# Separate arrival semaphore for the constant squares, within the set-up phase shared by the engines of a pre-LayerNorm retention and sign-weight FFN kernel

A Trainium2 kernel in raw Bass, reviewed for correctness before it was run.

## The reference

~~~python
import numpy as np
import jax
import jax.numpy as jnp
def _softmax(x, axis=-1):
    return jax.nn.softmax(x, axis=axis)
def _gelu(x):
    return jax.nn.gelu(x, approximate=True)
def _silu(x):
    return jax.nn.silu(x)
def _sigmoid(x):
    return jax.nn.sigmoid(x)
def _layernorm(x, axis=-1, eps=1e-05):
    m = jnp.mean(x, axis=axis, keepdims=True)
    v = jnp.var(x, axis=axis, keepdims=True)
    return (x - m) / jnp.sqrt(v + eps)
def _scatter_add(tgt, idx, src, axis=0):
    return tgt.at[idx].add(src)
def _segment_sum(src, seg, n):
    return jax.ops.segment_sum(src, seg, n)
kernel_name = 'mk_seq_preln_d1_jaxref_r4_8678d0'
def setup_inputs(seed: int=0):
    np.random.seed(seed)
    _w = jnp.asarray
    def _L0_attn_setup():
        import math
        import jax, jax.numpy as jnp
        import numpy as np
        N_HEADS = 8
        EPS = 1e-05
        key = jax.random.key(seed)
        ks = jax.random.split(key, 5)
        B, L, D = (4, 512, 256)
        w_scale = 0.02
        return {'x': jax.random.normal(ks[0], (B, L, D), dtype=jnp.float32), 'Wq': jax.random.normal(ks[1], (D, D), dtype=jnp.float32) * w_scale, 'Wk': jax.random.normal(ks[2], (D, D), dtype=jnp.float32) * w_scale, 'Wv': jax.random.normal(ks[3], (D, D), dtype=jnp.float32) * w_scale, 'Wo': jax.random.normal(ks[4], (D, D), dtype=jnp.float32) * w_scale, 'gn_weight': jnp.ones((D,), dtype=jnp.float32), 'gn_bias': jnp.zeros((D,), dtype=jnp.float32)}
    _L0_attn_in = _L0_attn_setup()
    def _L0_ffn_setup():
        import jax, jax.numpy as jnp
        import numpy as np
        MAX_VAL = 100.0
        key = jax.random.key(seed)
        k1, k2, k3 = jax.random.split(key, 3)
        B, S, D_IN, D_OUT = (4, 2048, 256, 256)
        x = jax.random.normal(k1, (B, S, D_IN), dtype=jnp.float32)
        weights = jax.random.normal(k2, (D_OUT, D_IN), dtype=jnp.float32)
        scale = jnp.ones((D_OUT,), dtype=jnp.float32)
        bias = jax.random.normal(k3, (D_OUT,), dtype=jnp.float32)
        return {'x': x, 'weights': weights, 'scale': scale, 'bias': bias}
    _L0_ffn_in = _L0_ffn_setup()
    _d = {'L0_attn_x': _L0_attn_in['x'], 'L0_attn_Wq': _L0_attn_in['Wq'], 'L0_attn_Wk': _L0_attn_in['Wk'], 'L0_attn_Wv': _L0_attn_in['Wv'], 'L0_attn_Wo': _L0_attn_in['Wo'], 'L0_attn_gn_weight': _L0_attn_in['gn_weight'], 'L0_attn_gn_bias': _L0_attn_in['gn_bias'], 'L0_ffn_weights': _L0_ffn_in['weights'], 'L0_ffn_scale': _L0_ffn_in['scale'], 'L0_ffn_bias': _L0_ffn_in['bias']}
    _x0 = _d['L0_attn_x']
    _d['L0_attn_x'] = jax.random.normal(jax.random.fold_in(jax.random.key(seed), 1), (8, 512, 256), dtype=_x0.dtype)
    del _x0
    return _d
def reference(L0_attn_x, L0_attn_Wq, L0_attn_Wk, L0_attn_Wv, L0_attn_Wo, L0_attn_gn_weight, L0_attn_gn_bias, L0_ffn_weights, L0_ffn_scale, L0_ffn_bias):
    def _L0_attn_ref(x, Wq, Wk, Wv, Wo, gn_weight, gn_bias):
        import math
        import jax, jax.numpy as jnp
        import numpy as np
        N_HEADS = 8
        EPS = 1e-05
        B, L, D = x.shape
        H = N_HEADS
        dh = D // H
        gammas = 1.0 - jnp.exp(jnp.linspace(math.log(1.0 / 32.0), math.log(1.0 / 512.0), H)).astype(x.dtype)
        def proj(W):
            return (x @ W.T).reshape(B, L, H, dh).transpose(1, 0, 2, 3)
        qT, kT, vT = (proj(Wq), proj(Wk), proj(Wv))
        g = gammas[None, :, None, None]
        def step(S, qkv_t):
            q_t, k_t, v_t = qkv_t
            S = g * S + k_t[..., :, None] * v_t[..., None, :]
            y_t = jnp.einsum('bhde,bhd->bhe', S, q_t)
            return (S, y_t)
        S0 = jnp.zeros((B, H, dh, dh), dtype=x.dtype)
        _, ys = jax.lax.scan(step, S0, (qT, kT, vT))
        out = ys.transpose(1, 0, 2, 3)
        mean = out.mean(axis=(1, 3), keepdims=True)
        var = out.var(axis=(1, 3), keepdims=True)
        out = (out - mean) * jax.lax.rsqrt(var + EPS)
        out = out.reshape(B, L, D) * gn_weight + gn_bias
        return out @ Wo.T
    def _L0_ffn_ref(x, weights, scale, bias):
        import jax, jax.numpy as jnp
        import numpy as np
        MAX_VAL = 100.0
        w = (weights >= 0.0).astype(x.dtype) * 2.0 - 1.0
        y = jnp.einsum('bsi,oi->bso', x, w)
        y = y * scale + bias
        y = jnp.clip(y, -MAX_VAL, MAX_VAL)
        return y
    x = L0_attn_x
    x = x + _L0_attn_ref(_layernorm(x, axis=-1), L0_attn_Wq, L0_attn_Wk, L0_attn_Wv, L0_attn_Wo, L0_attn_gn_weight, L0_attn_gn_bias)
    x = x + _L0_ffn_ref(_layernorm(x, axis=-1), L0_ffn_weights, L0_ffn_scale, L0_ffn_bias)
    return x
_drawn_inputs = setup_inputs
def setup_inputs(seed=0):
    import zlib
    import numpy as np
    out = dict(_drawn_inputs(seed))
    spreads = {'L0_attn_gn_weight': (1.0, 0.2),
     'L0_attn_gn_bias': (0.0, 0.298),
     'L0_ffn_scale': (1.0, 0.2)}
    factors = {}
    for name, (base, spread) in spreads.items():
        noise = np.random.default_rng([zlib.crc32(name.encode()), seed]).standard_normal(out[name].shape)
        drawn = base * np.exp(spread * noise) if base else spread * noise
        out[name] = jnp.asarray(drawn.astype(out[name].dtype))
    for name, factor in factors.items():
        out[name] = (out[name] * factor).astype(out[name].dtype)
    return out
~~~

## The kernel before

This version failed with a semaphore race:

~~~text
SemaphoreRace: DVE (I-1163) waits for semaphore $100 w_in >= 16, which can be met by SP (I-54) (incremented it to 16) and also by SP (I-61) (incremented it to 96): on hardware the wait may pass after either.
~~~

~~~python
from contextlib import ExitStack
import numpy as np
import concourse.bass as bass
from concourse import mybir
F32 = mybir.dt.float32
F16 = mybir.dt.float16
ALU = mybir.AluOpType
ACT = mybir.ActivationFunctionType
P = 128
B = 8
L = 512
D = 256
H = 8
DH = D // H
KC = D // P
HG = P // DH
NT = L // P
EPS = 1e-5
MAX_VAL = 100.0
class Seq:
    def __init__(self, offset, turn=None):
        self.offset, self.turn = offset, turn
        self.parity = offset % 2
    def __add__(self, k):
        return Seq(self.offset + k, self.turn)
    def count(self, each, more=0):
        fixed = self.offset * each + more
        return fixed if self.turn is None else self.turn * (2 * each) + fixed
    def same_parity_count(self, each, more=0):
        fixed = self.offset // 2 * each + more
        return fixed if self.turn is None else self.turn * each + fixed
    def is_(self, n):
        return self.turn is None and self.offset == n
def build(nc, x, wq_n, wk_n, wv_n, wo_t, ffn_t, columns, decay_q, decay_k, squares, out):
    x_v = x.rearrange("b (j p) c -> b p j c", p=P)
    out_v = out.rearrange("b (j p) c -> b p j c", p=P)
    halves = lambda w: w.rearrange("(k p) n -> p k n", p=P)
    with ExitStack() as ctx:
        def sb(name, shape, dt=F32):
            return ctx.enter_context(nc.sbuf_tensor(name, shape, dt))
        def sem(name):
            return ctx.enter_context(nc.semaphore(name))
        wn = [sb(f"wn{m}", [P, KC, D]) for m in range(3)]
        rowmax = sb("rowmax", [P, 3, KC])
        rowinv = sb("rowinv", [P, 3, KC])
        unscale = sb("unscale", [P, 3, KC])
        unscale_v2 = sb("unscale_v2", [P, KC])
        wscaled = [sb(f"wscaled{m}", [P, KC, D]) for m in range(3)]
        w16 = [sb(f"w16_{m}", [P, 2, KC, D], F16) for m in range(3)]
        w16T = [sb(f"w16T_{m}", [P, 2, KC, D], F16) for m in range(3)]
        ident16 = sb("ident16", [P, P], F16)
        wo = sb("wo", [P, KC, D])
        woscaled = sb("woscaled", [P, KC, D])
        wo16 = sb("wo16", [P, 2, KC, D], F16)
        reach = sb("reach", [P, 4])
        reach_all = sb("reach_all", [P, 2])
        reach_inv = sb("reach_inv", [P, 2])
        gn_abs = sb("gn_abs", [P, 2, KC])
        gn_cols = sb("gn_cols", [P, 2, KC])
        out_scale = sb("out_scale", [P, 1])
        wf = sb("wf", [P, KC, D])
        wpos = sb("wpos", [P, KC, D])
        wsign = sb("wsign", [P, KC, D], F16)
        cols = sb("cols", [P, 4, KC])
        dq = sb("dq", [P, KC, L])
        dk = sb("dk", [P, KC, L])
        sq = sb("sq", [P, 4, P])
        ident, causal, same_head, head_avg = (sq[:, n, :] for n in range(4))
        neg_half = sb("neg_half", [P, NT])
        dve_gate, pool_gate = sb("dve_gate", [P, 1]), sb("pool_gate", [P, 1])
        xs = [sb(f"xs{p}", [P, NT, D]) for p in range(2)]
        st1 = sb("st1", [P, NT, 6])
        mv1 = sb("mv1", [P, NT, 2])
        nm1 = sb("nm1", [P, NT])
        ve1 = sb("ve1", [P, NT])
        rs1 = sb("rs1", [P, NT])
        xn = sb("xn", [P, NT, D])
        xh = sb("xh", [P, KC, L], F16)
        xl = sb("xl", [P, KC, L], F16)
        qT = sb("qT", [P, KC, L])
        kT = sb("kT", [P, KC, L])
        ktok = sb("ktok", [P, NT, D])
        v = sb("v", [P, NT, D])
        probs = [sb(f"probs{p}", [P, HG, P]) for p in range(2)]
        state = [sb(f"state{p}", [P, KC, P]) for p in range(2)]
        gst = sb("gst", [P, KC, 6])
        gmv = sb("gmv", [P, KC, 2])
        gm = sb("gm", [P, KC])
        gv = sb("gv", [P, KC])
        gmean = sb("gmean", [P, KC])
        ga = sb("ga", [P, KC])
        gdev = sb("gdev", [P, KC])
        gdev2 = sb("gdev2", [P, KC])
        gz = sb("gz", [P, KC])
        gve = sb("gve", [P, KC])
        grs = sb("grs", [P, KC])
        gscale = sb("gscale", [P, KC])
        gms = sb("gms", [P, KC])
        gbias = sb("gbias", [P, KC])
        yn = sb("yn", [P, KC, L])
        yh = sb("yh", [P, KC, L], F16)
        yl = sb("yl", [P, KC, L], F16)
        x1 = [sb(f"x1_{p}", [P, NT, D]) for p in range(2)]
        st2 = sb("st2", [P, NT, 6])
        mv2 = sb("mv2", [P, NT, 2])
        nm2 = sb("nm2", [P, NT])
        ve2 = sb("ve2", [P, NT])
        rs2 = sb("rs2", [P, NT])
        nb2 = sb("nb2", [P, NT])
        xn2 = sb("xn2", [P, NT, D])
        hi = sb("hi", [P, KC, L], F16)
        lo = sb("lo", [P, KC, L], F16)
        fT = sb("fT", [P, KC, L])
        clipped = sb("clipped", [P, NT, D])
        res = [sb(f"res{p}", [P, NT, D]) for p in range(2)]
        ps = ctx.enter_context(nc.psum_tensor("ps", [P, 8, 512], F32))
        Y, STATE, MISC = 4, 6, 7
        w_in = sem("w_in")
        x_in = [sem(f"x_in{p}") for p in range(2)]
        stored = [sem(f"stored{p}") for p in range(2)]
        weight_in = [sem(f"weight_in{m}") for m in range(3)]
        set_up, w16_ok, wT_ps, wT_sb = sem("set_up"), sem("w16_ok"), sem("wT_ps"), sem("wT_sb")
        reach_ok, reach_max, wo_ok = sem("reach_ok"), sem("reach_max"), sem("wo_ok")
        xnT_ps, q_ps, k_ps, v_ps = sem("xnT_ps"), sem("q_ps"), sem("k_ps"), sem("v_ps")
        gn_ps, wo_ps, ktok_ps = sem("gn_ps"), sem("wo_ps"), sem("ktok_ps")
        scores_ps = sem("scores_ps")
        state_ps = sem("state_ps")
        y_ps = sem("y_ps")
        xn2T_ps, ffn_ps, back_ps = sem("xn2T_ps"), sem("ffn_ps"), sem("back_ps")
        aggr1, ln1_st = sem("aggr1"), sem("ln1_st")
        q_sb, k_sb = sem("q_sb"), sem("k_sb")
        gn_st = sem("gn_st")
        x1_sb = sem("x1_sb")
        aggr2, ln2_st = sem("aggr2"), sem("ln2_st")
        masked = sem("masked")
        state_sb = sem("state_sb")
        xl_sb, yh_sb, yl_sb = sem("xl_sb"), sem("yh_sb"), sem("yl_sb")
        lo_sb, clip_sb = sem("lo_sb"), sem("clip_sb")
        xh_sb, v_sb, yn_sb, ktok_sb = sem("xh_sb"), sem("v_sb"), sem("yn_sb"), sem("ktok_sb")
        hi_sb, fT_sb = sem("hi_sb"), sem("fT_sb")
        const_ok, x_copied = sem("const_ok"), sem("x_copied")
        rs1_ok, xn_ok, grs_ok, rs2_ok, nb2_ok, xn2_ok, res_ok = (
            sem(n) for n in ("rs1_ok", "xn_ok", "grs_ok", "rs2_ok", "nb2_ok", "xn2_ok", "res_ok"))
        xn2b_ok = sem("xn2b_ok")
        UNITS = NT * KC
        GN_STEPS = 16
        UNIT = 1024.0
        FITS = 2.0 ** 14
        FREE = 1
        N_W = 6 * 16
        def steps(eng, step):
            step(Seq(0), True)
            with eng.Fori(0, (B - 2) // 2) as r:
                odd = Seq(1, r)
                step(odd, True)
                step(odd + 1, True)
            step(Seq(B - 1), True, last=True)
            step(Seq(B), False, last=True)
        block = ctx.enter_context(nc.Block())
        @block.sync
        def _(sp):
            def load_x(s):
                if not s.is_(1):
                    sp.wait_ge(xn_ok, (s + -1).count(1))
                    sp.wait_ge(x_copied, (s + -1).count(1))
                sp.dma_start(xs[s.parity][:, :, :], x_v[s.count(1)]).then_inc(x_in[s.parity], 16)
            sp.dma_start(xs[0][:, :, :], x_v[0]).then_inc(x_in[0], 16)
            rows = lambda w: w.rearrange("(g p) n -> p g n", p=P)
            sp.dma_start(wn[0][:, :, :], rows(wq_n)).then_inc(weight_in[0], 16)
            sp.dma_start(sq[:, :, :], squares.rearrange("n p m -> p n m")).then_inc(w_in, 16)
            sp.dma_start(wn[1][:, :, :], rows(wk_n)).then_inc(weight_in[1], 16)
            sp.dma_start(wn[2][:, :, :], rows(wv_n)).then_inc(weight_in[2], 16)
            for sbuf, dram in ((dq, halves(decay_q)), (dk, halves(decay_k)), (cols, columns),
                               (wo, halves(wo_t)), (wf, halves(ffn_t))):
                sp.dma_start(sbuf[:, :, :], dram).then_inc(w_in, 16)
            sp.dma_start(xs[1][:, :, :], x_v[1]).then_inc(x_in[1], 16)
            def step(cur, has_cur, last=False):
                is_first = cur.is_(0)
                if is_first:
                    return
                prev = cur + -1
                if not last:
                    load_x(cur + 1)
                sp.wait_ge(res_ok, prev.count(1, 1 + FREE))
                sp.dma_start(out_v[prev.count(1)], res[prev.parity][:, :, :]).then_inc(stored[prev.parity], 16)
            steps(sp, step)
            for p in range(2):
                sp.wait_ge(stored[p], 16 * (B // 2) + FREE)
        @block.tensor
        def _(pe):
            def xn_transposes(s, kc):
                if kc == 0:
                    pe.wait_ge(xn_ok, s.count(1, 1))
                for j in range(NT):
                    mm = pe.transpose(ps[:, MISC, j * P:(j + 1) * P], xn[:, j, kc * P:(kc + 1) * P], ident)
                mm.then_inc(xnT_ps, 1)
            PARTS = ((0, 0), (0, 1), (1, 0))
            def project_qk(s, m, bank, done, g):
                n = 0
                for pw, px in PARTS:
                    for kc in range(KC):
                        mm = pe.matmul(ps[:, bank + g, :], w16T[m][:, pw, kc, g * P:(g + 1) * P],
                                       (xh, xl)[px][:, kc, :], start=(n == 0), stop=(n == 3 * KC - 1))
                        n += 1
                mm.then_inc(done, 1)
            def project_v(s, half):
                bank = (MISC, STATE)[half]
                for j in range(2):
                    t, n = 2 * half + j, 0
                    for px, pw in PARTS:
                        for kc in range(KC):
                            mm = pe.matmul(ps[:, bank, j * D:(j + 1) * D], (xh, xl)[px][:, kc, t * P:(t + 1) * P],
                                           w16T[2][:, pw, kc, :], start=(n == 0), stop=(n == 3 * KC - 1))
                            n += 1
                mm.then_inc(v_ps, 1)
            def out_projection(s, half):
                for j in range(2):
                    t, n = 2 * half + j, 0
                    for py, pw in PARTS:
                        for kc in range(KC):
                            mm = pe.matmul(ps[:, Y + half, j * D:(j + 1) * D], (yh, yl)[py][:, kc, t * P:(t + 1) * P],
                                           wo16[:, pw, kc, :], start=(n == 0), stop=(n == 3 * KC - 1))
                            n += 1
                mm.then_inc(wo_ps, 1)
            def k_transposes(s, half):
                for j in range(2):
                    c = 2 * half + j
                    for g in range(KC):
                        mm = pe.transpose(ps[:, 2 + half, j * D + g * P:j * D + (g + 1) * P],
                                          kT[:, g, c * P:(c + 1) * P], ident)
                mm.then_inc(ktok_ps, 1)
            def scores(s, u):
                c, g = divmod(u, KC)
                for h in range(HG):
                    rows = slice(h * DH, (h + 1) * DH)
                    mm = pe.matmul(ps[:, h, 0:P], kT[rows, g, c * P:(c + 1) * P], qT[rows, g, c * P:(c + 1) * P],
                                   start=True, stop=True)
                mm.then_inc(scores_ps, 1)
            def update_state(s, c):
                if c == 0:
                    pe.wait_ge(v_sb, s.count(2, 2))
                else:
                    pe.wait_ge(state_sb, s.count(3, c))
                for g in range(KC):
                    mm = pe.matmul(ps[:, STATE, g * P:(g + 1) * P], ktok[:, c, g * P:(g + 1) * P],
                                   v[:, c, g * P:(g + 1) * P], start=(c == 0 and g == 0), stop=(c == NT - 2),
                                   skip_group_check=True)
                mm.then_inc(state_ps, 1)
            def outputs(s, u):
                c, g = divmod(u, KC)
                ys = ps[:, Y + g, c * P:(c + 1) * P]
                if c:
                    if g == 0:
                        pe.wait_ge(state_sb, s.count(3, c))
                    pe.matmul(ys, state[(c - 1) % 2][:, g, :], qT[:, g, c * P:(c + 1) * P],
                              start=True, stop=False, skip_group_check=True)
                for h in range(HG):
                    mm = pe.matmul(ps[h * DH:(h + 1) * DH, Y + g, c * P:(c + 1) * P],
                                   v[:, c, g * P + h * DH:g * P + (h + 1) * DH], probs[u % 2][:, h, :],
                                   start=(c == 0), stop=True, skip_group_check=True)
                if c == NT - 1:
                    mm.then_inc(y_ps, 1)
            def xn2_transposes(s, kc):
                if kc == 0:
                    pe.wait_ge(xn2_ok, s.count(1, 1 + FREE))
                    pe.wait_ge(xn2b_ok, s.count(1, 1))
                for j in range(NT):
                    mm = pe.transpose(ps[:, MISC, j * P:(j + 1) * P], xn2[:, j, kc * P:(kc + 1) * P], ident)
                mm.then_inc(xn2T_ps, 1)
            def ffn(s, o):
                n = 0
                for part in (hi, lo):
                    for kc in range(KC):
                        mm = pe.matmul(ps[:, MISC, :], wsign[:, kc, o * P:(o + 1) * P], part[:, kc, :],
                                       start=(n == 0), stop=(n == 2 * KC - 1))
                        n += 1
                mm.then_inc(ffn_ps, 1)
            def back_transposes(s, half):
                for j in range(2):
                    t = 2 * half + j
                    for o in range(KC):
                        mm = pe.transpose(ps[:, MISC, j * D + o * P:j * D + (o + 1) * P],
                                          fT[:, o, t * P:(t + 1) * P], ident)
                mm.then_inc(back_ps, 1)
            def misc(n, cur, has_cur, last):
                prev = cur + -1
                has_prev = not (cur.is_(0))
                if n is None:
                    return
                if n < 2 and not last:
                    nxt = cur + 1
                    if n == 0:
                        pe.wait_ge(v_sb, cur.count(2, 1))
                    else:
                        pe.wait_ge(xl_sb, nxt.count(2, 1))
                    xn_transposes(nxt, n)
                if not has_prev:
                    return
                if n == 2:
                    if not last:
                        pe.wait_ge(xl_sb, cur.count(2, 4))
                    elif has_cur:
                        pe.wait_ge(v_sb, cur.count(2, 1))
                    xn2_transposes(prev, 0)
                if n == 3:
                    pe.wait_ge(lo_sb, prev.count(2, 1))
                    xn2_transposes(prev, 1)
                if n == 4:
                    pe.wait_ge(lo_sb, prev.count(2, 2))
                    ffn(prev, 0)
                if n == 5:
                    pe.wait_ge(fT_sb, prev.count(2, 1))
                    ffn(prev, 1)
                if n == 6:
                    pe.wait_ge(fT_sb, prev.count(2, 2))
                    back_transposes(prev, 0)
                if n == 7:
                    pe.wait_ge(clip_sb, prev.count(2, 1 + FREE))
                    back_transposes(prev, 1)
            MISC_AT = (1, None, 2, 3, 4, 5, 6, 7)
            def step(cur, has_cur, last=False):
                has_prev = not cur.is_(0)
                prev = cur + -1
                if has_cur:
                    pe.wait_ge(xl_sb, cur.count(2, 2))
                    if has_prev:
                        pe.wait_ge(masked, cur.count(UNITS))
                    for g in range(KC):
                        project_qk(cur, 0, 0, q_ps, g)
                if has_prev:
                    pe.wait_ge(gn_st, prev.count(GN_STEPS, 6))
                    if not cur.is_(1):
                        pe.wait_ge(clip_sb, prev.count(2, FREE))
                    pe.matmul(ps[:, MISC, 0:KC], head_avg, gm[:, :], start=True, stop=True).then_inc(gn_ps, 1)
                if has_cur:
                    project_qk(cur, 1, 2, k_ps, 0)
                if has_prev:
                    pe.wait_ge(gn_st, prev.count(GN_STEPS, 10))
                    pe.matmul(ps[:, MISC, 0:KC], head_avg, gz[:, :], start=True, stop=True).then_inc(gn_ps, 1)
                if has_cur:
                    project_qk(cur, 1, 2, k_ps, 1)
                    if has_prev:
                        pe.wait_ge(gn_st, prev.count(GN_STEPS, 11))
                    project_v(cur, 0)
                    if has_prev:
                        pe.wait_ge(state_sb, cur.count(3))
                    project_v(cur, 1)
                    pe.wait_ge(k_sb, cur.count(2, 2))
                    for half in range(2):
                        k_transposes(cur, half)
                if has_prev:
                    if cur.is_(1):
                        pe.wait_ge(wo_ok, 1)
                    pe.wait_ge(yl_sb, prev.count(2, 2))
                    out_projection(prev, 0)
                if has_cur:
                    pe.wait_ge(q_sb, cur.count(2, 2))
                    pe.wait_ge(ktok_sb, cur.count(2, 2))
                    scores(cur, 0)
                if has_prev:
                    out_projection(prev, 1)
                if has_cur:
                    misc(0, cur, has_cur, last)
                    update_state(cur, 0)
                    for u in range(UNITS):
                        c, g = divmod(u, KC)
                        pe.wait_ge(masked, cur.count(UNITS, u + 1))
                        if u + 1 < UNITS:
                            scores(cur, u + 1)
                        if has_prev and c == 0:
                            pe.wait_ge(x1_sb, prev.count(2, 1 + g))
                        outputs(cur, u)
                        if g == 0 and 0 < c < NT - 1:
                            update_state(cur, c)
                        misc(MISC_AT[u], cur, has_cur, last)
                else:
                    for n in range(2, 8):
                        misc(n, cur, has_cur, last)
            for m in range(3):
                pe.wait_ge(w16_ok, m + 1)
                bank = ps[:, m, :].bitcast(F16).rearrange("p (h k d) -> p h k d", h=2, k=KC)
                for part in range(2):
                    for kc in range(KC):
                        for g in range(KC):
                            mm = pe.transpose(bank[:, part, kc, g * P:(g + 1) * P],
                                              w16[m][:, part, g, kc * P:(kc + 1) * P], ident16[:, :])
                mm.then_inc(wT_ps, 1)
            xn_transposes(Seq(0), 0)
            pe.wait_ge(xl_sb, 1)
            xn_transposes(Seq(0), 1)
            pe.wait_ge(wT_sb, 3)
            steps(pe, step)
        @block.vector
        def _(dve):
            def ln_tile(j, src, st, aggr):
                dve.bn_stats(st[:, j, :], src[:, j, :]).then_inc(aggr, 1)
            def ln_sums(s, st, mv, nm, ve, aggr, done):
                dve.wait_ge(aggr, s.count(2 * NT, NT))
                dve.memset(dve_gate[:, :], 0.0)
                for j in range(NT):
                    dve.bn_aggr(mv[:, j, :], st[:, j, :]).then_inc(aggr, 1)
                dve.wait_ge(aggr, s.count(2 * NT, 2 * NT))
                dve.tensor_scalar(ve[:, :], mv[:, :, 1], EPS, None, ALU.add).then_inc(done, 1)
                dve.tensor_scalar(nm[:, :], mv[:, :, 0], -1.0, None, ALU.mult).then_inc(done, 1)
            def ln1(s):
                dve.wait_ge(x_in[s.parity], s.same_parity_count(16, 16))
                if not s.is_(0):
                    dve.wait_ge(xn_ok, s.count(1))
                for j in range(NT):
                    ln_tile(j, xs[s.parity], st1, aggr1)
                ln_sums(s, st1, mv1, nm1, ve1, aggr1, ln1_st)
            def ln2_tile(s, j):
                dve.wait_ge(x1_sb, s.count(2, 1 + j // 2))
                if j == 0 and not s.is_(0):
                    dve.wait_ge(xn2_ok, s.count(1, FREE))
                    dve.wait_ge(xn2T_ps, s.count(2, FREE))
                ln_tile(j, x1[s.parity], st2, aggr2)
            def ln2_sums(s):
                ln_sums(s, st2, mv2, nm2, ve2, aggr2, ln2_st)
            def decayed(s, g, bank, seen, table, dst, done):
                dve.wait_ge(seen, s.count(2, g + 1))
                dve.tensor_tensor(dst[:, g, :], ps[:, bank + g, :], table[:, g, :], ALU.mult).then_inc(done, 1)
            def gn_row(s, g):
                dve.wait_ge(y_ps, s.count(2, g + 1))
                dve.bn_stats(gst[:, g, :], ps[:, Y + g, :]).then_inc(gn_st, 1)
            def gn_rows(s):
                dve.wait_ge(gn_st, s.count(GN_STEPS, 2))
                dve.memset(dve_gate[:, :], 0.0)
                for g in range(KC):
                    dve.bn_aggr(gmv[:, g, :], gst[:, g, :]).then_inc(gn_st, 1)
                dve.wait_ge(gn_st, s.count(GN_STEPS, 4))
                dve.tensor_tensor(gm[:, :], gmv[:, :, 0], unscale[:, 2, :], ALU.mult).then_inc(gn_st, 1)
                dve.tensor_tensor(gv[:, :], gmv[:, :, 1], unscale_v2[:, :], ALU.mult).then_inc(gn_st, 1)
            def gn_deviation(s):
                dve.wait_ge(gn_ps, s.count(2, 1))
                dve.tensor_tensor(gdev[:, :], ps[:, MISC, 0:KC], gm[:, :], ALU.subtract).then_inc(gn_st, 1)
                dve.tensor_copy(gmean[:, :], ps[:, MISC, 0:KC]).then_inc(gn_st, 1)
                dve.wait_ge(gn_st, s.count(GN_STEPS, 8))
                dve.tensor_tensor(gdev2[:, :], gdev[:, :], gdev[:, :], ALU.mult).then_inc(gn_st, 1)
                dve.wait_ge(gn_st, s.count(GN_STEPS, 9))
                dve.tensor_tensor(gz[:, :], gdev2[:, :], gv[:, :], ALU.add).then_inc(gn_st, 1)
            def gn_variance(s):
                dve.wait_ge(gn_ps, s.count(2, 2))
                dve.tensor_scalar(gve[:, :], ps[:, MISC, 0:KC], EPS, None, ALU.add).then_inc(gn_st, 1)
            def gn_affine(s):
                dve.wait_ge(grs_ok, s.count(1, 1))
                dve.tensor_tensor(ga[:, :], grs[:, :], gn_cols[:, 0, :], ALU.mult).then_inc(gn_st, 1)
                dve.wait_ge(gn_st, s.count(GN_STEPS, 12))
                dve.tensor_tensor(gscale[:, :], ga[:, :], unscale[:, 2, :], ALU.mult).then_inc(gn_st, 1)
                dve.tensor_tensor(gms[:, :], gmean[:, :], ga[:, :], ALU.mult).then_inc(gn_st, 1)
                dve.wait_ge(gn_st, s.count(GN_STEPS, 14))
                dve.tensor_tensor(gbias[:, :], gn_cols[:, 1, :], gms[:, :], ALU.subtract).then_inc(gn_st, 2)
            def split_yn(s):
                for g in range(KC):
                    dve.wait_ge(yn_sb, s.count(2, g + 1))
                    dve.tensor_copy(yh[:, g, :], yn[:, g, :]).then_inc(yh_sb, 1)
                for g in range(KC):
                    dve.wait_ge(yh_sb, s.count(2, g + 1))
                    dve.tensor_tensor(yl[:, g, :], yn[:, g, :], yh[:, g, :], ALU.subtract).then_inc(yl_sb, 1)
            def residual(s, half):
                dve.wait_ge(wo_ps, s.count(2, half + 1))
                if half == 0:
                    dve.wait_ge(x_copied, s.count(1, 1))
                j = slice(2 * half, 2 * half + 2)
                dve.scalar_tensor_tensor(x1[s.parity][:, j, :], ps[:, Y + half, :].rearrange("p (j c) -> p j c", j=2),
                                         out_scale[:, :], x1[s.parity][:, j, :], ALU.mult, ALU.add).then_inc(x1_sb, 1)
            def mask(s, u):
                dve.wait_ge(scores_ps, s.count(UNITS, u + 1))
                dve.tensor_tensor(probs[u % 2][:, :, :], ps[:, 0:HG, 0:P],
                                  causal.rearrange("p (a t) -> p a t", a=1).broadcast_to([P, HG, P]),
                                  ALU.mult).then_inc(masked, 1)
            def copy_state(s, c):
                dve.wait_ge(state_ps, s.count(3, c + 1))
                dve.tensor_tensor(state[c % 2][:, :, :], ps[:, STATE, 0:KC * P].rearrange("p (g n) -> p g n", g=KC),
                                  same_head.rearrange("p (a t) -> p a t", a=1).broadcast_to([P, KC, P]),
                                  ALU.mult).then_inc(state_sb, 1)
            def xn_low(s, kc):
                dve.wait_ge(xh_sb, s.count(2, kc + 1))
                dve.tensor_tensor(xl[:, kc, :], ps[:, MISC, :], xh[:, kc, :], ALU.subtract).then_inc(xl_sb, 1)
            def low_part(s, kc):
                dve.wait_ge(hi_sb, s.count(2, kc + 1))
                dve.tensor_tensor(lo[:, kc, :], ps[:, MISC, :], hi[:, kc, :], ALU.subtract).then_inc(lo_sb, 1)
            def clip(s, half):
                dve.wait_ge(back_ps, s.count(2, half + 1))
                if half == 0 and not (s.is_(0)):
                    dve.wait_ge(res_ok, s.count(1, FREE))
                dve.tensor_scalar(clipped[:, 2 * half:2 * half + 2, :],
                                  ps[:, MISC, :].rearrange("p (j c) -> p j c", j=2),
                                  MAX_VAL, -MAX_VAL, ALU.min, ALU.max).then_inc(clip_sb, 1)
            def step(cur, has_cur, last=False):
                has_prev = not (cur.is_(0))
                prev = cur + -1
                if has_prev:
                    gn_rows(prev)
                if has_cur:
                    decayed(cur, 0, 0, q_ps, dq, qT, q_sb)
                if has_prev:
                    gn_deviation(prev)
                if has_cur:
                    decayed(cur, 1, 0, q_ps, dq, qT, q_sb)
                if has_prev:
                    gn_variance(prev)
                    gn_affine(prev)
                if has_cur:
                    for g in range(KC):
                        decayed(cur, g, 2, k_ps, dk, kT, k_sb)
                if has_prev:
                    split_yn(prev)
                if not last:
                    ln1(cur + 1)
                if has_prev:
                    residual(prev, 0)
                if not has_cur:
                    residual(prev, 1)
                    for j in range(NT):
                        ln2_tile(prev, j)
                    ln2_sums(prev)
                    low_part(prev, 0)
                    low_part(prev, 1)
                    clip(prev, 0)
                    clip(prev, 1)
                    return
                for u in range(UNITS):
                    c, g = divmod(u, KC)
                    mask(cur, u)
                    if g == 0 and c < NT - 1:
                        copy_state(cur, c)
                    if u == 0:
                        if has_prev:
                            residual(prev, 1)
                        if not last:
                            xn_low(cur + 1, 0)
                        if has_prev:
                            ln2_tile(prev, 0)
                    if u == 1:
                        if not last:
                            xn_low(cur + 1, 1)
                        if has_prev:
                            for j in range(1, NT):
                                ln2_tile(prev, j)
                            ln2_sums(prev)
                    if u in (3, 4) and has_prev:
                        low_part(prev, u - 3)
                    if u == 7:
                        gn_row(cur, 0)
                        if has_prev:
                            clip(prev, 0)
                            clip(prev, 1)
                        gn_row(cur, 1)
            ln1(Seq(0))
            chain = [0]
            def after(ins):
                chain[0] += 1
                ins.then_inc(set_up, 1)
                dve.wait_ge(set_up, chain[0])
            dve.wait_ge(w_in, 16)
            after(dve.tensor_copy(ident16[:, :], ident))
            for m in range(3):
                dve.wait_ge(weight_in[m], 16)
                after(dve.tensor_reduce(rowmax[:, m, :], wn[m][:, :, :], mybir.AxisListType.X, ALU.max,
                                        apply_absolute_value=True))
                after(dve.tensor_scalar(unscale[:, m, :], rowmax[:, m, :], 1e-30, 1.0 / UNIT, ALU.max, ALU.mult))
                after(dve.reciprocal(rowinv[:, m, :], unscale[:, m, :]))
                for g in range(KC):
                    ins = dve.tensor_scalar(wscaled[m][:, g, :], wn[m][:, g, :], rowinv[:, m, g:g + 1], None,
                                            ALU.mult)
                after(ins)
                after(dve.tensor_copy(w16[m][:, 0, :, :], wscaled[m][:, :, :]))
                dve.tensor_tensor(w16[m][:, 1, :, :], wscaled[m][:, :, :], w16[m][:, 0, :, :],
                                  ALU.subtract).then_inc(w16_ok, 1)
                if m == 0:
                    xn_low(Seq(0), 0)
                    xn_low(Seq(0), 1)
            dve.wait_ge(w_in, N_W)
            after(dve.tensor_tensor(unscale_v2[:, :], unscale[:, 2, :], unscale[:, 2, :], ALU.mult))
            for table, m in ((dq, 0), (dk, 1)):
                for g in range(KC):
                    ins = dve.tensor_scalar(table[:, g, :], table[:, g, :], unscale[:, m, g:g + 1], None, ALU.mult)
            after(ins)
            after(dve.tensor_reduce(reach[:, 0:1], wo[:, :, :], mybir.AxisListType.XY, ALU.max,
                                    apply_absolute_value=True))
            after(dve.tensor_scalar(gn_abs[:, :, :], cols[:, 0:2, :], -1.0, None, ALU.mult))
            after(dve.tensor_tensor(gn_abs[:, :, :], gn_abs[:, :, :], cols[:, 0:2, :], ALU.max))
            after(dve.scalar_tensor_tensor(reach[:, 2:4], gn_abs[:, 0, :], float(L * DH) ** 0.5, gn_abs[:, 1, :],
                                           ALU.mult, ALU.add))
            dve.tensor_reduce(reach[:, 1:2], reach[:, 2:4], mybir.AxisListType.X, ALU.max).then_inc(reach_ok, 1)
            dve.wait_ge(reach_max, 1)
            after(dve.tensor_scalar(reach_all[:, :], reach_all[:, :], 1e-30, None, ALU.max))
            after(dve.reciprocal(reach_inv[:, :], reach_all[:, :]))
            after(dve.tensor_scalar(out_scale[:, :], reach_all[:, 0:1], reach_all[:, 1:2], 1.0 / (UNIT * FITS),
                                    ALU.mult, ALU.mult))
            after(dve.tensor_scalar(woscaled[:, :, :], wo[:, :, :], reach_inv[:, 0:1], UNIT, ALU.mult, ALU.mult))
            after(dve.tensor_scalar(gn_cols[:, :, :], cols[:, 0:2, :], reach_inv[:, 1:2], FITS, ALU.mult, ALU.mult))
            after(dve.tensor_copy(wo16[:, 0, :, :], woscaled[:, :, :]))
            after(dve.tensor_tensor(wo16[:, 1, :, :], woscaled[:, :, :], wo16[:, 0, :, :], ALU.subtract))
            after(dve.tensor_scalar(wpos[:, :, :], wf[:, :, :], 0.0, 2.0, ALU.is_ge, ALU.mult))
            dve.tensor_scalar(wsign[:, :, :], wpos[:, :, :], -1.0, None, ALU.add).then_inc(wo_ok, 1)
            steps(dve, step)
        @block.scalar
        def _(act):
            def copy_xh(s, kc):
                act.wait_ge(xnT_ps, s.count(2, kc + 1))
                act.copy(xh[:, kc, :], ps[:, MISC, :]).then_inc(xh_sb, 1)
            def step(cur, has_cur, last=False):
                has_prev = not (cur.is_(0))
                prev = cur + -1
                if has_cur:
                    act.wait_ge(x_in[cur.parity], cur.same_parity_count(16, 16))
                    if not (cur.is_(0) or cur.is_(1)):
                        act.wait_ge(res_ok, prev.count(1, FREE))
                    act.copy(x1[cur.parity][:, :, :], xs[cur.parity][:, :, :]).then_inc(x_copied, 1)
                if has_prev:
                    act.wait_ge(gn_st, prev.count(GN_STEPS, GN_STEPS))
                    for g in range(KC):
                        act.activation(yn[:, g, :], ps[:, Y + g, :], ACT.Identity, bias=gbias[:, g:g + 1],
                                       scale=gscale[:, g:g + 1]).then_inc(yn_sb, 1)
                if has_cur:
                    for half in range(2):
                        act.wait_ge(v_ps, cur.count(2, half + 1))
                        act.copy(v[:, 2 * half:2 * half + 2, :],
                                 ps[:, (MISC, STATE)[half], :].rearrange("p (j c) -> p j c", j=2)).then_inc(v_sb, 1)
                    for half in range(2):
                        act.wait_ge(ktok_ps, cur.count(2, half + 1))
                        act.copy(ktok[:, 2 * half:2 * half + 2, :],
                                 ps[:, 2 + half, :].rearrange("p (j c) -> p j c", j=2)).then_inc(ktok_sb, 1)
                if not last:
                    for kc in range(KC):
                        copy_xh(cur + 1, kc)
                if has_prev:
                    act.wait_ge(nb2_ok, prev.count(1, 1))
                    if not prev.is_(0):
                        act.wait_ge(xn2T_ps, prev.count(2, FREE))
                    for j in range(NT // 2, NT):
                        ins = act.activation(xn2[:, j, :], x1[prev.parity][:, j, :], ACT.Identity,
                                             bias=nb2[:, j:j + 1], scale=rs2[:, j:j + 1])
                    ins.then_inc(xn2b_ok, 1)
                    for kc in range(KC):
                        act.wait_ge(xn2T_ps, prev.count(2, kc + 1 + FREE))
                        act.copy(hi[:, kc, :], ps[:, MISC, :]).then_inc(hi_sb, 1)
                    for o in range(KC):
                        act.wait_ge(ffn_ps, prev.count(2, o + 1))
                        act.activation(fT[:, o, :], ps[:, MISC, :], ACT.Identity, bias=cols[:, 3, o:o + 1],
                                       scale=cols[:, 2, o:o + 1]).then_inc(fT_sb, 1)
            for kc in range(KC):
                copy_xh(Seq(0), kc)
            for m in range(3):
                act.wait_ge(wT_ps, m + 1)
                act.copy(w16T[m][:, :, :, :].rearrange("p h k d -> p (h k d)"),
                         ps[:, m, :].bitcast(F16)).then_inc(wT_sb, 1)
            act.wait_ge(w_in, N_W)
            steps(act, step)
        @block.gpsimd
        def _(pool):
            pool.memset(neg_half[:, :], -0.5).then_inc(const_ok, 1)
            for done in (res_ok, xn2_ok, xn2T_ps, clip_sb, *stored):
                pool.sem_inc(done, FREE)
            pool.wait_ge(const_ok, 1)
            def norm1(s):
                pool.wait_ge(ln1_st, s.count(2, 2))
                pool.tensor_tensor(rs1[:, :], ve1[:, :], neg_half[:, :], ALU.pow).then_inc(rs1_ok, 1)
                pool.wait_ge(rs1_ok, s.count(1, 1))
                if not s.is_(0):
                    pool.wait_ge(xnT_ps, s.count(2))
                pool.tensor_tensor(pool_gate[:, :], neg_half[:, 0:1], neg_half[:, 0:1], ALU.add)
                for j in range(NT):
                    ins = pool.tensor_scalar(xn[:, j, :], xs[s.parity][:, j, :], nm1[:, j:j + 1], rs1[:, j:j + 1],
                                             ALU.add, ALU.mult)
                ins.then_inc(xn_ok, 1)
            def norm2(s):
                pool.wait_ge(ln2_st, s.count(2, 2))
                pool.tensor_tensor(rs2[:, :], ve2[:, :], neg_half[:, :], ALU.pow).then_inc(rs2_ok, 1)
                pool.wait_ge(rs2_ok, s.count(1, 1))
                if not s.is_(0):
                    pool.wait_ge(xn2T_ps, s.count(2, FREE))
                pool.tensor_tensor(nb2[:, :], nm2[:, :], rs2[:, :], ALU.mult).then_inc(nb2_ok, 1)
                for j in range(NT // 2):
                    ins = pool.tensor_scalar(xn2[:, j, :], x1[s.parity][:, j, :], nm2[:, j:j + 1], rs2[:, j:j + 1],
                                             ALU.add, ALU.mult)
                ins.then_inc(xn2_ok, 1)
            def step(cur, has_cur, last=False):
                has_prev = not (cur.is_(0))
                prev = cur + -1
                if has_prev:
                    pool.wait_ge(gn_st, prev.count(GN_STEPS, 11))
                    pool.tensor_tensor(grs[:, :], gve[:, :], neg_half[:, 0:KC], ALU.pow).then_inc(grs_ok, 1)
                if not last:
                    norm1(cur + 1)
                if has_prev:
                    norm2(prev)
                    pool.wait_ge(clip_sb, prev.count(2, 2 + FREE))
                    if not prev.is_(0):
                        pool.wait_ge(stored[prev.parity], prev.same_parity_count(16, FREE))
                    pool.tensor_tensor(res[prev.parity][:, :, :], clipped[:, :, :], x1[prev.parity][:, :, :],
                                       ALU.add).then_inc(res_ok, 1)
            norm1(Seq(0))
            pool.wait_ge(reach_ok, 1)
            pool.partition_all_reduce(reach_all[:, :], reach[:, 0:2], P, bass.bass_isa.ReduceOp.max).then_inc(reach_max, 1)
            steps(pool, step)
def constants():
    start, stop = np.log(1.0 / 32.0), np.log(1.0 / 512.0)
    ramp = np.linspace(start, stop, H).astype(np.float32)
    gamma = (np.float32(1.0) - np.exp(ramp)).astype(np.float64)
    power = np.arange(L) - L // 2
    by_head = gamma[:, None] ** power[None, :]
    decay_q = np.repeat(by_head, DH, axis=0).astype(np.float32)
    decay_k = np.repeat(1.0 / by_head, DH, axis=0).astype(np.float32)
    n = np.arange(P)
    same = (n[:, None] // DH) == (n[None, :] // DH)
    squares = np.stack([np.eye(P), n[:, None] <= n[None, :], same, same / DH]).astype(np.float32)
    return decay_q, decay_k, squares
def by_partition(vectors):
    return np.stack(vectors).reshape(len(vectors), KC, P).transpose(2, 0, 1)
def kernel(**inputs):
    import numpy as _np
    import concourse.bacc as _bacc
    from concourse import mybir as _mybir
    from concourse.bass_utils import run_bass_kernel_spmd as _run
    nc = _bacc.Bacc("TRN2", target_bir_lowering=False, num_devices=1)
    a = {k: _np.asarray(v) for k, v in inputs.items()}
    decay_q, decay_k, squares = constants()
    given = {
        "x": a["L0_attn_x"],
        "wq": a["L0_attn_Wq"], "wk": a["L0_attn_Wk"], "wv": a["L0_attn_Wv"],
        "wo_t": a["L0_attn_Wo"].T, "ffn_t": a["L0_ffn_weights"].T,
        "columns": by_partition([a["L0_attn_gn_weight"], a["L0_attn_gn_bias"], a["L0_ffn_scale"], a["L0_ffn_bias"]]),
        "decay_q": decay_q, "decay_k": decay_k, "squares": squares,
    }
    given = {k: _np.ascontiguousarray(v) for k, v in given.items()}
    aps = [nc.dram_tensor(k, v.shape, _mybir.dt.from_np(v.dtype), kind="ExternalInput").ap() for k, v in given.items()]
    res = nc.dram_tensor("res_out", given["x"].shape, _mybir.dt.from_np(given["x"].dtype), kind="ExternalOutput").ap()
    build(nc, *aps, res)
    r = _run(nc, [given], core_ids=[0])
    return r.results[0]["res_out"]
~~~

## The change

The constant matrices in `sq` (identity, causal mask, head mask, head average) are needed before the other constants. Their load therefore gets its own semaphore, `squares_in`, so that a wait for them can be met by that one DMA only. The five remaining constant loads stay on `w_in` and are waited for together, with `N_W` reduced to 80. TensorE also waits for `squares_in` directly before its first transposes, and the rest of the eight-sequence pipeline is kept as it was.

~~~diff
--- before.py
+++ after.py
@@ -114,9 +114,9 @@
         clipped = sb("clipped", [P, NT, D])
         res = [sb(f"res{p}", [P, NT, D]) for p in range(2)]
         ps = ctx.enter_context(nc.psum_tensor("ps", [P, 8, 512], F32))
         Y, STATE, MISC = 4, 6, 7
-        w_in = sem("w_in")
+        w_in, squares_in = sem("w_in"), sem("squares_in")
         x_in = [sem(f"x_in{p}") for p in range(2)]
         stored = [sem(f"stored{p}") for p in range(2)]
         weight_in = [sem(f"weight_in{m}") for m in range(3)]
         set_up, w16_ok, wT_ps, wT_sb = sem("set_up"), sem("w16_ok"), sem("wT_ps"), sem("wT_sb")
@@ -146,9 +146,9 @@
         GN_STEPS = 16
         UNIT = 1024.0
         FITS = 2.0 ** 14
         FREE = 1
-        N_W = 6 * 16
+        N_W = 5 * 16
         def steps(eng, step):
             step(Seq(0), True)
             with eng.Fori(0, (B - 2) // 2) as r:
                 odd = Seq(1, r)
@@ -166,9 +166,9 @@
                 sp.dma_start(xs[s.parity][:, :, :], x_v[s.count(1)]).then_inc(x_in[s.parity], 16)
             sp.dma_start(xs[0][:, :, :], x_v[0]).then_inc(x_in[0], 16)
             rows = lambda w: w.rearrange("(g p) n -> p g n", p=P)
             sp.dma_start(wn[0][:, :, :], rows(wq_n)).then_inc(weight_in[0], 16)
-            sp.dma_start(sq[:, :, :], squares.rearrange("n p m -> p n m")).then_inc(w_in, 16)
+            sp.dma_start(sq[:, :, :], squares.rearrange("n p m -> p n m")).then_inc(squares_in, 16)
             sp.dma_start(wn[1][:, :, :], rows(wk_n)).then_inc(weight_in[1], 16)
             sp.dma_start(wn[2][:, :, :], rows(wv_n)).then_inc(weight_in[2], 16)
             for sbuf, dram in ((dq, halves(decay_q)), (dk, halves(decay_k)), (cols, columns),
                                (wo, halves(wo_t)), (wf, halves(ffn_t))):
@@ -375,8 +375,9 @@
                         misc(MISC_AT[u], cur, has_cur, last)
                 else:
                     for n in range(2, 8):
                         misc(n, cur, has_cur, last)
+            pe.wait_ge(squares_in, 16)
             for m in range(3):
                 pe.wait_ge(w16_ok, m + 1)
                 bank = ps[:, m, :].bitcast(F16).rearrange("p (h k d) -> p h k d", h=2, k=KC)
                 for part in range(2):
@@ -552,9 +553,9 @@
             def after(ins):
                 chain[0] += 1
                 ins.then_inc(set_up, 1)
                 dve.wait_ge(set_up, chain[0])
-            dve.wait_ge(w_in, 16)
+            dve.wait_ge(squares_in, 16)
             after(dve.tensor_copy(ident16[:, :], ident))
             for m in range(3):
                 dve.wait_ge(weight_in[m], 16)
                 after(dve.tensor_reduce(rowmax[:, m, :], wn[m][:, :, :], mybir.AxisListType.X, ALU.max,
~~~

## The check

The check is the build for the chip, then a run in the instruction-level simulator with its race detector on. The run must end, and the outputs must be finite and agree with the reference within bounds. The ways it can end:

A. it passes
B. a data race: two accesses to the same memory (SBUF, PSUM or DRAM) that nothing orders, a PSUM bank conflict among them
C. a semaphore race: a wait that different increments can meet, or an increment or clear that is not ordered with a wait and can change what the wait sees
D. deadlock or hang: instructions wait on each other for ever, whether the build finds the cycle, the simulator stops, or the run times out
E. NaN or inf turns up in an output or on the way
F. wrong values: finite, but they differ from the reference by more than the check allows
G. a read of memory that was never written or still holds another tile's data, or an access out of bounds
H. the build refuses the kernel: no space, an operand or instruction that the hardware rules do not allow, or a check of the builder such as low-precision accumulation
I. the chip stops the program with an error

## The review, before the run

**The changed semaphores.** `squares_in` has one producer, the `sq` DMA, which adds 16. Its two waits, on PE and DVE, are both for 16, so no other increment can meet them. `w_in` now carries five loads (`dq`, `dk`, `cols`, `wo`, `wf`), which is 80. Both remaining waits use `N_W = 5 * 16`, the full total, so no subset can meet them. The Trainium skill ("DMA: Bandwidth & Descriptors") warns against taking a partial count from a semaphore that several DMAs in flight share. That complaint is answered here.

**Other load semaphores.** Each `weight_in[m]` has one DMA. `x_in[0]` gets its second load only after `xn_ok >= 1` and `x_copied >= 1`, and both follow the waits for 16. `stored[p]` starts at 1 from Pool and ends at 16·4+1, which matches the last SP wait.

**Counts per sequence.** `gn_st` sums to 2+2+2+2+1+1+1+1+2+2 = 16, equal to `GN_STEPS`. `scores_ps` and `masked` give 8, and `state_ps` and `state_sb` give 3. The transpose, projection, FFN and clip semaphores give 2 each. The `FREE` credits come from Pool before anything that depends on them.

**Set-up order across engines: least trust.** The program order of each engine before `steps` is as follows.

- PE: wait `squares_in`, then `for m in range(3): pe.wait_ge(w16_ok, m + 1)` with the weight transposes. Only after all three trips comes `xn_transposes(Seq(0), 0)`, the first increment of `xnT_ps`.
- ACT: `copy_xh(Seq(0), 0)` comes first. It waits for `xnT_ps >= 1` and then gives `xh_sb`.
- DVE: `ln1(Seq(0))`, `ident16`, then the weight loop. In trip 0 it raises `w16_ok` to 1. Then, still inside that trip, `if m == 0:` runs `xn_low(Seq(0), 0)`, which begins with `dve.wait_ge(xh_sb, s.count(2, kc + 1))`, that is `xh_sb >= 1`.

With real values, PE passes `w16_ok >= 1`, transposes weight 0 into bank 0 and sets `wT_ps` to 1. It then waits for `w16_ok >= 2`. DVE raises `w16_ok` to 2 only in trip 1, but it stands in trip 0 at `xh_sb >= 1`. `xh_sb` is incremented only in `copy_xh`, and ACT stands there at `xnT_ps >= 1`. `xnT_ps` is incremented only in `xn_transposes`, which PE reaches after `w16_ok >= 3`.

The cycle is PE → DVE → ACT → PE, with `w16_ok` = 1, `xh_sb` = 0 and `xnT_ps` = 0. No other increment of these semaphores exists, and the order of DMA arrival cannot change it.

The other engines do not break it. Pool finishes `norm1(Seq(0))` and waits for `reach_ok`, which DVE gives later. SP waits for `x_copied >= 1`, which ACT gives later.

The previous version has the same order. Its DVE stopped being checked cleanly at the `w_in >= 16` wait, ahead of this point, so that report does not show that the later set-up works.

**Could something else be reported first?** Before the stall, DVE's m=0 chain waits on `set_up` after each dependent step. `ident16` and `w16[0]` reach PE through `w16_ok`. Pool reads `ve1` and `nm1` after `ln1_st >= 2`, and reads `neg_half` after `const_ok`. Bank 0 has no reader yet, and MISC is untouched. The reads reached so far all have earlier writes. No race, NaN or unwritten read shows in this prefix.

**Build and numerics.** The diff adds one semaphore, about sixty in all against the 256 on the core, of which some are reserved, and changes no shape or operand. The weight bank holds 2·2·256 fp16 values, exactly 2 KiB. Numerics are not reached.

**Remedy.** Either PE should run the sequence-0 transposes after weight 0 and before waiting for weight 1, or DVE should run `xn_low(Seq(0), …)` after its three weights.

A 1%, B 1%, C 2%, D 93%, E 0.5%, F 0.5%, G 0.5%, H 1%, I 0.5%

Forecast: D

## The result

The version deadlocked.

~~~text
DeadlockException: Deadlock detected!
simulate(): machine quiescent with 61 timeline(s) still parked — deadlock:
  core 0 I-1180: parked on SemWait { wait: SyncWait { sync_type: semaphore, id: 144, ant_name: Some("xh_sb"), wait_mode: sem_ge_imm, wait_value: Some(1), wait_reg: None }, receive_overhead_ns: 7 }
  core 0 I-1182: parked on DeviceAcquire { device: Engine { engine: DVE, component: WAIT_STAGE }, role: OTHER, parts: DeviceParts { mask: 65535, mode: 0 } }
  core 0 I-1184: parked on DeviceAcquire { device: Engine { engine: DVE, component: WAIT_STAGE }, role: OTHER, parts: DeviceParts { mask: 65535, mode: 0 } }
  core 0 I-1186: parked on DeviceAcquire { device: Engine { engine: DVE, component: WAIT_STAGE }, role: OTHER, parts: DeviceParts { mask: 65535, mode: 0 } }
  core 0 I-1188: parked on DeviceAcquire { device: Engine { engine: DVE, component: WAIT_STAGE }, role: OTHER, parts: DeviceParts { mask: 65535, mode: 0 } }
  core 0 I-1190: parked on DeviceAcquire { device: Engine { engine: DVE, component: WAIT_STAGE }, role: OTHER, parts: DeviceParts { mask: 65535, mode: 0 } }
  core 0 I-1191: parked on DeviceAcquire { device: Engine { engine: DVE, component: WAIT_STAGE }, role: OTHER, parts: DeviceParts { mask: 65535, mode: 0 } }
  core 0 I-1193: parked on DeviceAcquire { device: Engine { engine: DVE, component: WAIT_STAGE }, role: OTHER, parts: DeviceParts { mask: 65535, mode: 0 } }
  core 0 I-1195: parked on DeviceAcquire { device: Engine { engine: DVE, component: WAIT_STAGE }, role: OTHER, parts: DeviceParts { mask: 65535, mode: 0 } }
  core 0 I-1203: parked on DeviceAcquire { device: Engine { engine: DVE, component: ISSUE_QUEUE }, role: OTHER, parts: DeviceParts { mask: 65535, mode: 0 } }
  core 0 I-123: parked on DeviceAcquire { device: Engine { engine: PE, component: WAIT_STAGE }, role: OTHER, parts: DeviceParts { mask: 65535, mode: 0 } }
  core 0 I-123: parked on SemWait { wait: SyncWait { sync_type: semaphore, id: 110, ant_name: Some("w16_ok"), wait_mode: sem_ge_imm, wait_value: Some(2), wait_reg: None }, receive_overhead_ns: 29 }
  core 0 I-124: parked on DeviceAcquire { device: Engine { engine: PE, component: WAIT_STAGE }, role: OTHER, parts: DeviceParts { mask: 65535, mode: 0 } }
  core 0 I-125: parked on DeviceAcquire { device: Engine { engine: PE, component: WAIT_STAGE }, role: OTHER, parts: DeviceParts { mask: 65535, mode: 0 } }
  core 0 I-126: parked on DeviceAcquire { device: Engine { engine: PE, component: WAIT_STAGE }, role: OTHER, parts: DeviceParts { mask: 65535,
~~~

## The repair

A later version passed the same check. Against the failing version:

~~~diff
--- before.py
+++ after.py
@@ -386,9 +386,10 @@
                             mm = pe.transpose(bank[:, part, kc, g * P:(g + 1) * P],
                                               w16[m][:, part, g, kc * P:(kc + 1) * P], ident16[:, :])
                 mm.then_inc(wT_ps, 1)
-            xn_transposes(Seq(0), 0)
-            pe.wait_ge(xl_sb, 1)
-            xn_transposes(Seq(0), 1)
+                if m == 0:
+                    xn_transposes(Seq(0), 0)
+                    pe.wait_ge(xl_sb, 1)
+                    xn_transposes(Seq(0), 1)
             pe.wait_ge(wT_sb, 3)
             steps(pe, step)
         @block.vector
@@ -642,12 +643,13 @@
                         act.wait_ge(ffn_ps, prev.count(2, o + 1))
                         act.activation(fT[:, o, :], ps[:, MISC, :], ACT.Identity, bias=cols[:, 3, o:o + 1],
                                        scale=cols[:, 2, o:o + 1]).then_inc(fT_sb, 1)
-            for kc in range(KC):
-                copy_xh(Seq(0), kc)
             for m in range(3):
                 act.wait_ge(wT_ps, m + 1)
                 act.copy(w16T[m][:, :, :, :].rearrange("p h k d -> p (h k d)"),
                          ps[:, m, :].bitcast(F16)).then_inc(wT_sb, 1)
+                if m == 0:
+                    for kc in range(KC):
+                        copy_xh(Seq(0), kc)
             act.wait_ge(w_in, N_W)
             steps(act, step)
         @block.gpsimd
~~~

## Which parts matter

Each of these was run through the same check:

- only the part of the repair at lines 389 to 391 (from `xn_transposes(Seq(0), 0)`) of the failing version: passed the check
- only the part of the repair at lines 645 to 646 (from `for kc in range(KC):`) of the failing version: deadlocked, as before
- only the part of the repair at lines 651 to 651 (from `act.wait_ge(w_in, N_W)`) of the failing version: deadlocked, as before

## Why

The fault is the set-up order on PE and DVE. The change did not write it: the diff neither adds nor removes any of the lines quoted below. The earlier race report stopped at DVE I-1163, whose wait (`w_in >= 16`) precedes this place in DVE's code. With that wait on its own semaphore, execution went on to the cycle.

Code order on each engine:

- PE, once its wait for `squares_in` is met, runs `for m in range(3):` with `pe.wait_ge(w16_ok, m + 1)` and the weight transposes. Only after all three trips come `xn_transposes(Seq(0), 0)`, `pe.wait_ge(xl_sb, 1)` and `xn_transposes(Seq(0), 1)`.
- DVE, in trip 0 of its weight loop, ends the weight with `.then_inc(w16_ok, 1)`. Still in that trip, under `if m == 0:`, it runs `xn_low(Seq(0), 0)`. Weights 1 and 2 follow later.
- ACT starts with `copy_xh(Seq(0), kc)`, whose first line is `act.wait_ge(xnT_ps, s.count(2, kc + 1))`. Its weight copies follow.

The arithmetic runs as follows. DVE raises `w16_ok` to 1, so PE passes trip 0 and then needs `m + 1` = 2 in trip 1. DVE would give that 2 in its own trip 1, but it stands at `xn_low(Seq(0), 0)`, which needs `xh_sb` ≥ 0·2+0+1 = 1. `xh_sb` comes only from `copy_xh`, where ACT needs `xnT_ps` ≥ 1. `xnT_ps` comes only from `xn_transposes`, which in PE's code lies behind `w16_ok` ≥ 3.

The message shows two sides of this: I-1180 parked on `xh_sb` with `wait_value: Some(1)`, and I-123 parked on `w16_ok` with `wait_value: Some(2)`. The only wait on `xh_sb` for 1 is `xn_low(Seq(0), 0)`, and the only wait on `w16_ok` for 2 is PE's trip with m = 1. The other printed entries are parked on the wait stage or issue queue of DVE or PE. ACT's wait on `xnT_ps` is not in the printed part, which is cut off; that side follows from the code.

The part of the repair that removes the fault is at lines 389 to 391, where the sequence-0 transposes move under `if m == 0:` in PE's weight loop. PE then gives `xnT_ps` = 1 after weight 0, ACT gives `xh_sb` = 1, and DVE gives `xl_sb` = 1. PE makes the second set of transposes, ACT and DVE finish the second half, and DVE goes on to weight 1. This part passed alone. It is a cure: no wait is deleted or weakened, and PE now follows the order in which DVE produces and consumes.

The ACT lines were not needed to pass this check. Removing the early `copy_xh` loop alone (645 to 646) deadlocked, and so did adding the later one alone (651). Since the PE part passed with ACT unchanged, ACT's old order was compatible with it. By reading, the two ACT parts together without the PE part would still deadlock, because PE would still stand at `w16_ok >= 2`; not run. What the ACT move gains, perhaps an earlier copy of bank 0, no run shows.

The runs do not show whether moving DVE's `xn_low(Seq(0), …)` behind its three weights would pass. By reading it would also open the cycle; not run.

## On a chip

Yes, by the code the same waits would hold each other on a chip and the execution would end in a timeout. The Trainium skill's "Debugging Trainium Hangs" names an unsatisfiable set of semaphore waits as a cause of kernel hangs, and its "TensorE: Matmul & The Clock Gate" says that only weight loads are pulled ahead while matmuls stay in program order, so PE would not reach the later transposes by itself. No run on a chip is shown.

## The review in hindsight

The review was right. The deciding step was to write out the set-up order of PE, ACT and DVE outside the changed lines and to put values on it: `w16_ok` = 1, `xh_sb` = 0, `xnT_ps` = 0. The tool confirmed the PE and DVE waits exactly.

It also noted that the earlier report came from a DVE wait ahead of this point, so that report said nothing in favour of the later set-up.

Its first remedy, running the sequence-0 transposes on PE after weight 0, is the part of the repair that passed alone. Its second, moving `xn_low` on DVE, was not run.

One sentence is loose: "No other increment of these semaphores exists". `copy_xh` and `xn_transposes` are called again inside `steps`, so `xh_sb` and `xnT_ps` do have later increments. They stand behind the parked waits in program order, so the conclusion is unaffected.

## What to carry to other kernels

When a repair clears a race reported early in a run, check the code behind that point as if it had never been run. Write the prologue of each engine as an ordered list of waits and increments, and walk them together with real values. If one engine interleaves two pieces of work, here weights and the first sequence, the engine that feeds it must not have to finish all of one piece before starting the other when that piece itself waits for later trips of the interleaving engine. Matching totals of increments and waits do not show that the order can be met.
